# A change to a kernel

A Trainium2 kernel in Tile. Each change is traced through the code before it is run; then its result is given, and at the end why.

## The inputs

From the reference program:

~~~python
kernel_name = 'mk_gnn_preln_d1_gnn_r8_42dbf4'
_drawn_inputs = setup_inputs
def setup_inputs(seed: int=0):
    np.random.seed(seed)
    _w = jnp.asarray
    def _rec_inputs():
        import jax
        import jax.numpy as jnp
        _gk = jax.random.key(seed)
        x = -0.0003713 + 1 * jax.random.normal(jax.random.fold_in(_gk, 1), (12500, 128), jnp.float32)
        src = jax.random.randint(jax.random.fold_in(_gk, 2), (200000,), 0, 12500, jnp.int32)
        dst = jax.random.randint(jax.random.fold_in(_gk, 3), (200000,), 0, 12500, jnp.int32)
        _o = jnp.argsort(dst, stable=True)
        src = src[_o]
        dst = dst[_o]
        edge_weight = jax.random.uniform(jax.random.fold_in(_gk, 12), (200000,), jnp.float32, 0.0, 0.999999)
        return (x, src, dst, edge_weight)
    x, src, dst, edge_weight = _rec_inputs()
    def _L0_gnn_setup():
        import jax
        import jax.numpy as jnp
        import numpy as np
        N = 12500
        D = 128
        M = 200000
        TOPK = 16
        DECAY_LAMBDA = 1.0
        key = jax.random.key(seed)
        ks = jax.random.split(key, 7)
        scale = 1.0 / np.sqrt(D)
        return {'node_feats': jax.random.normal(ks[0], (N, D), jnp.float32), 'edge_index': jax.random.randint(ks[1], (2, M), 0, N, dtype=jnp.int64), 'edge_dt': jax.random.uniform(ks[2], (M,), jnp.float32), 'W_self': jax.random.normal(ks[3], (D, D), jnp.float32) * scale, 'W_msg': jax.random.normal(ks[4], (D, D), jnp.float32) * scale, 'W_Q': jax.random.normal(ks[5], (D, D), jnp.float32) * scale, 'W_K': jax.random.normal(ks[6], (D, D), jnp.float32) * scale}
    _L0_gnn_all = _L0_gnn_setup()
    _L0_gnn_in = {k: v for k, v in _L0_gnn_all.items() if k in ('W_self', 'W_msg', 'W_Q', 'W_K')}
    del _L0_gnn_all
    return {'x': x, 'src': src, 'dst': dst, 'edge_weight': edge_weight, 'L0_gnn_W_self': _L0_gnn_in['W_self'], 'L0_gnn_W_msg': _L0_gnn_in['W_msg'], 'L0_gnn_W_Q': _L0_gnn_in['W_Q'], 'L0_gnn_W_K': _L0_gnn_in['W_K']}
def setup_inputs(seed=0):
    import zlib
    import numpy as np
    out = dict(_drawn_inputs(seed))
    spreads = {}
    factors = {}
    for name, (base, spread) in spreads.items():
        noise = np.random.default_rng([zlib.crc32(name.encode()), seed]).standard_normal(out[name].shape)
        drawn = base * np.exp(spread * noise) if base else spread * noise
        out[name] = jnp.asarray(drawn.astype(out[name].dtype))
    for name, factor in factors.items():
        out[name] = (out[name] * factor).astype(out[name].dtype)
    return out
~~~

## The kernel

This version passes the check below. Parts that the changes do not touch are left out, as marked.

~~~python
import math
from contextlib import ExitStack
import concourse.bass as bass
import concourse.tile as tile
from concourse import mybir
from concourse.bass import ds
from concourse.masks import make_identity
from concourse._compat import with_exitstack
F32 = mybir.dt.float32
BF16 = mybir.dt.bfloat16
I32 = mybir.dt.int32
U32 = mybir.dt.uint32
U8 = mybir.dt.uint8
AF = mybir.ActivationFunctionType
OP = mybir.AluOpType
AX = mybir.AxisListType
SP = mybir.EngineType.SP
ACT = mybir.EngineType.Activation
PSUM = bass.MemoryType.PSUM
P = 128
TOPK = 16
EPS = 1e-5
NEG = -(2.0 ** 120)
FLOOR = -(2.0 ** 119)
GC = 12
NQ = 4
QC = GC // NQ
QN = P // NQ
SQ = 32
HALO = 64
QE = QC * P
HW = QE + HALO
WB = -(-HW // P)
CPR = 14
GPR = 2
MID = QN // 2 - 1
BIG = 2.0 ** 110
CUT = -(2.0 ** 75)
LOW = -(2.0 ** 126)
LEAST, MOST = 2.0 ** -30, 4.0
RAW = 6
XRUN = 5
HB = 9
QB = 4
LATE = 11
FIRST_OFF, FIRST_COLS = 15, 11
ACT_COLS = (10, 6, 10, 10, 18)
DVE_COLS = (10, 11, 11, 11, 11, 11, 9)
TABLE_AT = 105440
SG = 2
AHEAD = 6
BN = 512
BT = BN // P
REACH = 64
MQ = REACH + QN // 2
MA = 2 * REACH + QN
def largest_divisor(n, most):
    return max(d for d in range(1, most + 1) if n % d == 0)
def bc(ap, n):
    return ap.unsqueeze(2).to_broadcast([ap.shape[0], ap.shape[1], n])
def upper(ap):
    return ap.bitcast(BF16).rearrange("p (n two) -> p n two", two=2)[:, :, 1]
# ... lines 63 to 75 left out
):
    nc = tc.nc
    N, D = x.shape
    (M,) = src.shape
    assert D == P and N >= BN and M < 1 << 24
    NT = -(-N // P)
    LAST = N - (NT - 1) * P
    CH = -(-M // P)
    G = -(-CH // GC)
    U = NQ * G
    NL = N * QE // M
    assert NL * M == N * QE
    NB = -(-N // BN)
    assert (CH - GC * (G - 1)) % QC == 0
    UV = -(-M // QE)
    RW = CPR * P
    RR = -(-CH // CPR)
    RF = M // RW
    REM = M - RF * RW
    assert RR <= P and RF > 1 and (REM == 0 or REM >= P)
    CW = max(GC * (G + 1), RR * CPR)
    DW = GPR * GC * P
    DR = -(-G // GPR)
    DL = HALO + DW + P
    DF = M // DW
    DK = DF if M > DF * DW else DF - 1
    NW = GPR * NQ
    assert DR <= P and DK > 1 and DK * DW + P <= M and DK == DR - 1
    RG, FG = 4, 2
    assert DR * GPR % RG == 0
    const = ctx.enter_context(tc.tile_pool(name="const", bufs=1))
    dram = ctx.enter_context(tc.tile_pool(name="dram", bufs=1, space=bass.MemoryType.DRAM))
    psum = ctx.enter_context(tc.tile_pool(name="psum", bufs=1, space=PSUM))
    h_tab = dram.tile([N, D], F32, name="h_tab")
    m_rows = dram.tile([DR * GPR, NQ * 2 * HW], BF16, name="m_rows")
    h_edges = dram.tile([M, D], F32, name="h_edges")
    d_tab = dram.tile([RR * RW], F32, name="d_tab")
    a_tab = dram.tile([RR * RW], I32, name="a_tab")
    def bank(tag, bufs):
        return psum.tile([P, 512], F32, tag=tag, bufs=bufs, name=tag)
    ident = const.tile([P, P], F32, name="ident")
    ones = const.tile([P, 1], F32, name="ones")
    nvec = const.tile([P, 1], F32, name="nvec")
    nmod = const.tile([P, 1], F32, name="nmod")
    apart = const.tile([2 * NQ + 1, P], BF16, name="apart")
    rels = [const.tile([2 * NQ + 1, RG * HW], BF16, name=f"rels{i}") for i in range(2)]
    qh = [const.tile([P, NQ * QN], F32, name=f"qh{i}") for i in range(QB)]
    wt = [const.tile([P, WB * P], F32, name=f"wt{i}") for i in range(2)]
    wT = [const.tile([P, WB * P], F32, name=f"wT{i}") for i in range(2)]
    acc = [psum.tile([P, 2, P], F32, name=f"acc{k}") for k in range(2)]
    a_qk = const.tile([P, P], F32, name="a_qk")
    wselfT = const.tile([P, P], F32, name="wselfT")
    wmsgT = const.tile([P, P], F32, name="wmsgT")
    idx_all = const.tile([P, CW], I32, name="idx_all")
    row_i = const.tile([1, U], I32, name="row_i")
    any_i = const.tile([1, 1], I32, name="any_i")
    uns = const.tile([1, 1], F32, name="uns")
    rows_pool = ctx.enter_context(tc.tile_pool(name="rows", bufs=1))
    own = [min(GC, CH - GC * g) for g in range(G)]
    per_pass = sum(ACT_COLS) + sum(DVE_COLS)
    off = [0] * G
    for n, g in enumerate(range(FIRST_OFF, G - LATE)):
        off[g] = (n + 1) * per_pass // P - n * per_pass // P
        assert own[g] == GC and off[g] < QC
    in_turn = [(g, k) for g in range(G) for k in range(P * off[g])]
    begins = {g: FIRST_COLS + n // per_pass for n, (g, k) in enumerate(in_turn) if k == 0}
    for n, (g, k) in enumerate(in_turn):
        assert FIRST_COLS + n // per_pass <= g - 3
    T = [{} for _ in range(G)]
    def gather(g, j0, j1, index, table=h_tab):
        if j0 == 0:
            T[g]["hs"] = rows_pool.tile([P, GC, D], F32, name="hs", bufs=HB)
        for j in range(j0, j1):
            d = nc.gpsimd.indirect_dma_start(
                out=T[g]["hs"][:, j, :], out_offset=None, in_=table[0:N, :],
                in_offset=bass.IndirectOffsetOnAxis(ap=index(j), axis=0))
        return d
    AT_ONCE = 32
    SYNC = mybir.DependencyInfo(mybir.DependencyClass.Sync, mybir.DependencyReason.DATA)
    pe = {}
    def gathers_begun(gs, table, after=None):
        for g in gs:
            d = gather(g, 0, 1, lambda j: idx_all[:, GC * g + j:GC * g + j + 1], table)
            if after is not None:
                tc.add_manual_dep(d.ins, after.ins.name, SYNC, reason="behind a step of x's norms")
            gather(g, 1, own[g], lambda j: idx_all[:, GC * g + j:GC * g + j + 1], table)
    def mm(*args, **how):
        pe["last"] = nc.tensor.matmul(*args, **how)
    def turn(*args):
        pe["last"] = nc.tensor.transpose(*args)
    def gather_next(g):
        gather(g, 0, own[g] - off[g], lambda j: idx_all[:, GC * g + j:GC * g + j + 1])
    def row_stats(pool, rows, n, name, between=lambda: None):
        st = pool.tile([rows.shape[0], n, 6], F32, bufs=1, name=f"st{name}")
        for t in range(n):
            if t == 3:
                between()
            nc.vector.bn_stats(st[:, t, :], rows[:, t, :])
        (m0, v0), (m1, v1) = ((st[:, :, k], st[:, :, k + 1]) for k in (1, 4))
        sm = pool.tile([rows.shape[0], n], F32, bufs=1, name=f"sm{name}")
        dm = pool.tile([rows.shape[0], n], F32, bufs=1, name=f"dm{name}")
        rs = pool.tile([rows.shape[0], n], F32, bufs=1, name=f"rs{name}")
        nc.vector.tensor_sub(dm, m0, m1)
        nc.vector.tensor_add(sm, m0, m1)
        nc.vector.scalar_tensor_tensor(dm, dm, D / 4.0, dm, op0=OP.mult, op1=OP.mult)
        nc.vector.tensor_add(rs, v0, v1)
        nc.vector.tensor_add(rs, rs, dm)
        nc.vector.tensor_scalar(rs, rs, 1.0 / D, EPS, op0=OP.mult, op1=OP.add)
        nc.scalar.sqrt(rs, rs)
        return rs, sm
    norms = []
    def normed(rows, n0, n1, rs, sm):
        if n0 == 0:
            nc.vector.reciprocal(rs, rs)
            nc.vector.scalar_tensor_tensor(sm, sm, -0.5, rs, op0=OP.mult, op1=OP.mult)
        for t in range(n0, n1):
            norms.append(nc.scalar.activation(rows[:, t, :], rows[:, t, :], AF.Relu, bias=sm[:, t:t + 1],
                                              scale=rs[:, t:t + 1]))
    def raw_stats(g):
        T[g]["raw"] = row_stats(rows_pool, T[g]["hs"], own[g], f"r{g % 2}")
    def raw_normed(g):
        normed(T[g]["hs"], 0, own[g], *T[g]["raw"])
    B = [{} for _ in range(NB)]
    tiles_of = lambda b: -(-(min(N, BN * (b + 1)) - BN * b) // P)
    def block_loaded(into, table, b):
        n = min(N, BN * (b + 1)) - BN * b
        full = n // P
        if full:
            nc.sync.dma_start(into[:, 0:full, :],
                              table[BN * b:BN * b + P * full, :].rearrange("(t p) d -> p t d", p=P))
        if n > P * full:
            nc.sync.dma_start(into[0:n - P * full, full, :], table[BN * b + P * full:BN * b + n, :])
    def load_h(b, table=h_tab):
        B[b]["hb"] = hb = rows_pool.tile([P, BT, D], F32, name="hb", bufs=2)
        if BN * (b + 1) > N:
            nc.vector.memset(hb, 0.0)
        block_loaded(hb, table, b)
    later = []
    order = ctx.enter_context(ExitStack())
    order.enter_context(tc.manual_schedule())
    HP = largest_divisor(N, P)
    HT = N // HP
# ... lines 218 to 224 left out
    with tc.tile_pool(name="edges", bufs=1) as ep, ExitStack() as stage:
        prep = stage.enter_context(tc.tile_pool(name="prep", bufs=1))
        src_r = ep.tile([RR, RW], I32, name="src_r")
        dst_r = ep.tile([DR, DL], I32, name="dst_r")
        ew_r = ep.tile([RR, RW], F32, name="ew_r")
        m_r = ep.tile([DR, NW, 2, HW], BF16, name="m_r")
        b_i = ep.tile([1, U], I32, name="b_i")
        bad = ep.tile([P, 4], F32, name="bad")
        row = ep.tile([1, 2, U + 1], F32, name="row")
        line = ep.tile([1, UV], F32, name="line")
        ws = [ep.tile([P, P], F32, name=f"w{k}_sb") for k in range(4)]
        def sixteens(a, b):
            m = b - (b - a) % 16
            return [(p, q) for p, q in ((a, m), (m, b)) if p < q]
        def load_rows(t, a):
            for p0, p1 in sixteens(0, RF):
                nc.sync.dma_start(t[p0:p1, 0:RW], a[p0 * RW:p1 * RW].rearrange("(p c) -> p c", c=RW))
            if REM:
                nc.sync.dma_start(t[RF:RF + 1, 0:REM], a[RF * RW:M].rearrange("(p c) -> p c", p=1))
                nc.sync.dma_start(t[RF:RF + 1, REM:RW], a[0:RW - REM].rearrange("(p c) -> p c", p=1))
        def to_columns(rows, lo, put):
            for j0 in range(0, CPR, 4):
                j1 = min(j0 + 4, CPR)
                pt = bank("t", 2)
                for j in range(j0, j1):
                    nc.tensor.transpose(pt[:, (j - j0) * RR:(j - j0 + 1) * RR],
                                        rows[:, lo + j * P:lo + (j + 1) * P], ident[0:RR, 0:RR])
                put(lambda t: t[:, j0:j1, :],
                    pt[:, 0:(j1 - j0) * RR].rearrange("e (j p) -> e j p", p=RR))
        first_i = ep.tile([P, AHEAD], I32, name="first_i")
# ... lines 255 to 262 left out
        nc.gpsimd.iota(line, pattern=[[NL, UV]], base=0, channel_multiplier=0,
                       allow_small_or_imprecise_dtypes=True)
        def load_dst():
            nc.sync.dma_start(dst_r[0:1, HALO:DL], dst[0:DW + P].rearrange("(p c) -> p c", p=1))
            for p0, p1 in sixteens(1, DK):
                nc.sync.dma_start(dst_r[p0:p1, :],
                                  bass.AP(dst.tensor, dst.offset + p0 * DW - HALO, [[DW, p1 - p0], [1, DL]]))
            nc.sync.dma_start(dst_r[DK:DK + 1, 0:HALO + M - DK * DW],
                              dst[DK * DW - HALO:M].rearrange("(p c) -> p c", p=1))
        xs, t = [], 0
        for i, n in enumerate(sizes):
            xg = prep.tile([HP, n, D], F32, name=f"xg{i}")
# ... lines 275 to 301 left out
        def finish(i):
            t0, n, xg = xs[i]
            normed(xg, 0, n, *stat[i])
            for a, b in cuts:
                nc.sync.dma_start(by_part(h_tab)[a:b, t0:t0 + n, :], xg[a:b])
            for node, g in pace.items():
                if t0 <= node < t0 + n:
                    gathers_begun((g,), x, norms[node])
        pace = {5: 1, 35: 2, 68: 3, 92: 4}
        first, count = row[:, 0, 0:U], row[:, 1, 0:U]
        side = ep.tile([P, NQ + 1], F32, name="side")
        lane = ep.tile([P, NQ], F32, name="lane")
        form = ep.tile([P, 2 * NQ + 1], F32, name="form")
        dst_f = dst_r.bitcast(F32)
        near = m_r[:, :, 0, :]
        def lanes_made():
# ... lines 318 to 327 left out
            mid = ep.tile([P, 1], F32, name="mid")
# ... lines 329 to 333 left out
        def firsts_made():
            nc.vector.tensor_scalar(row[:, 0, 1:UV], b_i[:, 1:UV], 1.0, None, op0=OP.add)
            nc.vector.tensor_sub(count, row[:, 0, 1:U + 1], first)
            nc.vector.tensor_copy(row_i, first)
            nc.vector.tensor_sub(line, row[:, 0, 0:UV], line)
        def nears_begun():
            gathers_begun((5,), x, nc.scalar.copy(dst_f, dst_r))
            for w in range(NW):
                c = HALO + QE * w
                nc.vector.tensor_scalar(near[:, w, :], dst_f[:, c:c + HW], dst_f[:, c - 1:c], float(MID + 1),
                                        op0=OP.subtract, op1=OP.subtract)
        def nears_made():
            nc.vector.tensor_scalar(near, near, -float(MID + 1), float(MID + 1), op0=OP.max, op1=OP.min)
        ahead = {1: lanes_made, 2: firsts_made}
        def between(i):
            if i in ahead:
                ahead[i]()
            finish(i)
# ... lines 352 to 384 left out
        FP = 512
        fell = ep.tile([DR, DW // FP], F32, name="fell")
        drops = ep.tile([DR, DW], BF16, name="drops")
# ... lines 388 to 393 left out
        spill = ep.tile([DR, NW], F32, name="spill")
# ... lines 395 to 399 left out
        ends = ep.tile([RR, 2], F32, name="ends")
# ... lines 401 to 405 left out
        flags = ep.tile([1, 4], F32, name="flags")
        nc.vector.tensor_reduce(flags[:, 0:1], count, axis=AX.X, op=OP.max)
        nc.vector.tensor_scalar(flags[:, 0:1], flags[:, 0:1], float(QN - 1), None, op0=OP.is_gt)
        nc.vector.tensor_tensor(line, line, line, op=OP.mult)
# ... lines 410 to 412 left out
        badc = rows_pool.tile([P, 4], F32, name="badc")
        nc.vector.tensor_copy(badc, bad)
    def all_checked():
        pb = bank("t", 2)
        nc.tensor.matmul(pb[0:1, 0:4], lhsT=ones, rhs=badc, start=True, stop=True)
        total = rows_pool.tile([1, 1], F32, name="total")
        nc.vector.tensor_reduce(total, pb[0:1, 0:4], axis=AX.X, op=OP.add)
        nc.vector.tensor_scalar(any_i, total, 1.0, None, op0=OP.min)
        nc.vector.tensor_scalar(uns, pb[0:1, 1:2], 1.0, None, op0=OP.min)
    later += [all_checked]
    def to_out(pool, po, hT_cols, agg, rden, x_t):
        agn = pool.tile([P, D], F32, name="agn")
        nc.scalar.activation(agn, agg, AF.Copy, scale=rden)
        nc.tensor.transpose(po[:, 0:P], agn, ident)
        aggT = pool.tile([P, P], F32, name="aggT")
        nc.scalar.copy(aggT, po[:, 0:P])
        nc.tensor.matmul(po[:, P:2 * P], lhsT=hT_cols, rhs=wselfT, start=True, stop=False)
        nc.tensor.matmul(po[:, P:2 * P], lhsT=aggT, rhs=wmsgT, start=False, stop=True)
        o = pool.tile([P, D], F32, name="o")
        nc.vector.scalar_tensor_tensor(o, po[:, P:2 * P], 0.0, x_t, op0=OP.max, op1=OP.add)
        return o
    def softmax_rest(pool, v16):
        top = pool.tile([P, 1], F32, name="top")
        nc.vector.tensor_scalar(top, v16[:, 0:1], FLOOR, None, op0=OP.max)
        nm = pool.tile([P, 1], F32, name="nm")
        nc.vector.tensor_scalar(nm, top, -1.0, None, op0=OP.mult)
        e16 = pool.tile([P, TOPK], F32, name="e16")
        den = pool.tile([P, 1], F32, name="den")
        nc.scalar.activation(e16, v16, AF.Exp, bias=nm, accum_out=den)
        rden = pool.tile([P, 1], F32, name="rden")
        nc.vector.tensor_scalar(rden, den, 0.25, None, op0=OP.max)
        nc.vector.reciprocal(rden, rden)
        return top, e16, rden
    with tc.tile_pool(name="win", bufs=2) as win:
        starts = {}
        table = win.tile([P, NB * BN], F32, name="table", bufs=1)
        def behind(d, product):
            if product is not None:
                tc.add_manual_dep(d.ins, product.ins.name, SYNC, reason="behind the last of some products")
        def starts_known(g):
            n = min(SG, G - g)
            valid = min(NQ * n, UV - NQ * g)
            _, found = nc.values_load_multi_w_load_instructions(
                row_i[0:1, NQ * g:NQ * g + valid], engines=[ACT], min_val=0, max_val=N,
                skip_runtime_bounds_check_because="nodes' numbers")
            for k, st in enumerate(found):
                starts[NQ * g + k] = st
        def at_window(u, base, cols):
            st = nc.s_assert_within(starts[u] - base, 0, cols - QN, skip_runtime_bounds_check_because="told by line")
            return ds(st, QN)
        windows = lambda g: own[g] // QC
        def h_turned(b):
            B[b]["ph"] = po = bank("o", 2)
            for t in range(tiles_of(b)):
                turn(po[:, t * P:(t + 1) * P], B[b]["hb"][:, t, :], ident)
        def h_out(b, by=None):
            n = tiles_of(b) * P
            B[b]["hT"] = table[:, BN * b:BN * b + BN]
            (by or nc.scalar.copy)(B[b]["hT"][:, 0:n], B[b]["ph"][:, 0:n])
        def q_made(b):
            n = tiles_of(b) * P
            B[b]["pq"] = po = bank("o", 2)
            mm(po[:, 0:n], lhsT=a_qk, rhs=B[b]["hT"][:, 0:n], start=True, stop=True)
        def q_window(b):
            if "q" not in B[b]:
                B[b]["q"] = win.tile([P, MQ + BN + MQ], F32, name="qw", bufs=4)
            return B[b]["q"]
        def q_out(b):
            n = tiles_of(b) * P
            po = B[b]["pq"]
            nc.scalar.copy(q_window(b)[:, MQ:MQ + n], po[:, 0:n])
            if b:
                nc.scalar.copy(q_window(b - 1)[:, MQ + BN:], po[:, 0:MQ])
            if b + 1 < NB:
                nc.scalar.copy(q_window(b + 1)[:, 0:MQ], po[:, BN - MQ:BN])
        def placed(g):
            if g % SG == 0:
                starts_known(g)
            for h in range(windows(g)):
                u = NQ * g + h
                b = (NL * u + QN // 2) // BN
                d = nc.scalar.copy(qh[g % QB][:, QN * h:QN * (h + 1)],
                                   B[b]["q"][:, at_window(u, BN * b - MQ, MQ + BN + MQ)])
                if h == 0 and g >= QB:
                    behind(d, T[g - QB]["scored"])
            T[g]["placed"] = d
        def load_faded(g0):
            into = win.tile([P, FG, HW], F32, name="faded")
            n = min(FG, G - g0)
            for g in range(g0, g0 + n):
                T[g]["faded"] = into[:, g - g0, :]
            whole = [k for k in range(n) if windows(g0 + k) == NQ]
            for k in [k for k in range(n) if k not in whole]:
                g = g0 + k
                nc.sync.dma_start(into[0:QN * windows(g), k, :],
                                  bass.AP(d_tab.tensor, d_tab.offset + GC * P * g, [[QE, windows(g)], [0, QN], [1, HW]]))
                nc.sync.dma_start(into[QN * windows(g):, k, :],
                                  bass.AP(d_tab.tensor, d_tab.offset + GC * P * g, [[0, P - QN * windows(g)], [1, HW]]))
            for h in range(NQ if whole else 0):
                nc.sync.dma_start(into[QN * h:QN * (h + 1), 0:len(whole), :],
                                  bass.AP(d_tab.tensor, d_tab.offset + GC * P * g0 + QE * h,
                                          [[0, QN], [GC * P, len(whole)], [1, HW]]))
        def load_rels(g):
            if g % RG == 0:
                d = nc.sync.dma_start(rels[g // RG % 2][0:2 * NQ, :].rearrange("k (g c) -> k g c", g=RG),
                                  m_rows[g:g + RG, :].rearrange("g (k c) -> k g c", k=2 * NQ))
                if g >= 2 * RG:
                    behind(d, T[g - RG - 1]["scored"])
            if g % FG == 0:
                load_faded(g)
        def numbers_loaded(g):
            T[g]["numbers"] = t = win.tile([1, P * off[g]], I32, name="numbers", bufs=3)
            T[g]["cols"] = win.tile([P, P * off[g]], F32, name="cols", bufs=5)
            e = (GC * (g + 1) - off[g]) * P
            nc.sync.dma_start(t, a_tab[e:e + P * off[g]].rearrange("(o p) -> o p", o=1))
        def at_byte(st):
            return nc.s_assert_within(st - TABLE_AT, 0, 4 * (N - 1),
                                      skip_runtime_bounds_check_because="four times a node's number")
        class Stream:
            def __init__(self, engine, copy, first, ns):
                self.engine, self.copy, self.first, self.ns = engine, copy, first, ns
                self.known = []
            def begin(self, i):
                n = (i - FIRST_COLS) * per_pass + self.first
                self.left = in_turn[n:n + sum(self.ns)] if n >= 0 else []
            def know(self, slot):
                mine, self.left = self.left[:self.ns[slot]], self.left[self.ns[slot]:]
                for g in sorted({g for g, k in mine}):
                    ks = [k for h, k in mine if h == g]
                    _, found = nc.values_load_multi_w_load_instructions(
                        T[g]["numbers"][0:1, ks[0]:ks[-1] + 1], engines=[self.engine], min_val=TABLE_AT,
                        max_val=TABLE_AT + 4 * (N - 1), skip_runtime_bounds_check_because="made of nodes' numbers")
                    self.known += [(g, k, st) for k, st in zip(ks, found)]
            def take(self, n=None):
                mine = self.known[:n]
                self.known = self.known[len(mine):]
                for g, k, st in mine:
                    self.copy(T[g]["cols"].bitcast(U8)[:, 4 * k:4 * k + 4], table.bitcast(U8)[:, ds(at_byte(st), 4)])
            def both(self, slot):
                self.know(slot)
                self.take()
        on_act = Stream(ACT, nc.scalar.copy, 0, ACT_COLS)
        on_dve = Stream(mybir.EngineType.DVE, nc.vector.tensor_copy, sum(ACT_COLS), DVE_COLS)
        def turned_begun(g):
            if "hdT" not in T[g]:
                T[g]["hdT"] = win.tile([P, GC * P], F32, name="hdT", bufs=3)
                if g == G - 1:
                    assert own[g] < GC
                    nc.vector.memset(T[g]["hdT"][:, own[g] * P:own[g] * P + HALO], 0.0)
        def edges_by_turns(g, c, m=4, by=None):
            gathered = own[g] - off[g]
            n = min(m, gathered - c)
            columned = off[g] and c + m >= own[g]
            if n > 0:
                turned_begun(g)
                pt = bank("t", 2)
                for j in range(n):
                    turn(pt[:, j * P:(j + 1) * P], T[g]["hs"][:, c + j, :], ident)
                if columned:
                    for j in range(off[g]):
                        turn(pt[:, (n + j) * P:(n + j + 1) * P], T[g]["cols"][:, j * P:(j + 1) * P], ident)
                out = by or (nc.vector.tensor_copy if c == 0 else nc.scalar.copy)
                T[g]["turned"] = out(T[g]["hdT"][:, c * P:(c + n) * P], pt[:, 0:n * P])
                if c == 0:
                    T[g]["first"] = T[g]["turned"]
                if columned:
                    T[g]["rows"] = win.tile([P, P * off[g]], F32, name="rows", bufs=4)
                    nc.vector.tensor_copy(T[g]["rows"], pt[:, n * P:(n + off[g]) * P])
                if g == 1 and c + n == GC:
                    gathers_begun((RAW + 2,), h_tab, T[g]["turned"])
        def pieces(g, h):
            a, b = QE * h, QE * (h + 1)
            cut = P * (own[g] - off[g])
            if b < P * own[g] or g == G - 1:
                out = [(0, T[g]["hdT"][:, a:b + HALO])]
            elif off[g]:
                out = [(0, T[g]["hdT"][:, a:cut])] if a < cut else []
                out += [(cut - a, T[g]["cols"]), (QE, T[g + 1]["hdT"][:, 0:HALO])]
            else:
                out = [(0, T[g]["hdT"][:, a:b]), (QE, T[g + 1]["hdT"][:, 0:HALO])]
            return out
        def scores(g, *hs):
            if 0 in hs:
                T[g]["ps"] = bank("s", 2)
            ps = T[g]["ps"]
            for h in hs:
                if h == 0:
                    mm(ps[:, 0:HW], lhsT=apart, rhs=rels[g // RG % 2][:, HW * (g % RG):HW * (g % RG + 1)],
                       start=True, stop=True)
                    for what in ("placed", "turned"):
                        behind(pe["last"], T[g].get(what))
                    if NQ - 1 in hs and g + 1 < G:
                        behind(pe["last"], T[g + 1].get("first"))
                if h < windows(g):
# ... lines 607 to 610 left out
        def searched(g):
            best_begun(g)
            first_out(g)
            exps(g)
            second(g)
            second_out(g)
            weights(g)
            one_over_sum(g)
        def best_begun(g, stream=None):
            T[g]["s"] = s = win.tile([P, HW], F32, name="s", bufs=1)
            T[g]["v16"] = v16 = win.tile([P, TOPK], F32, name="v16")
            T[g]["nm"] = nm = win.tile([P, 1], F32, name="nm")
            nc.vector.tensor_tensor(s, T[g]["ps"][:, 0:HW], T[g]["faded"], op=OP.mult)
            if stream:
                stream.both(0)
            nc.vector.max(v16[:, 0:8], s)
            if stream:
                stream.both(1)
            nc.vector.tensor_scalar(nm, v16[:, 0:1], CUT, -1.0, op0=OP.max, op1=OP.mult)
        def first_out(g):
            T[g]["rest"] = rest = win.tile([P, HW], F32, name="rest", bufs=1)
            nc.vector.match_replace(rest, T[g]["v16"][:, 0:8], T[g]["s"], LOW)
        def second(g):
            nc.vector.max(T[g]["v16"][:, 8:16], T[g]["rest"])
        def second_out(g):
            nc.vector.match_replace(T[g]["rest"], T[g]["v16"][:, 8:16], T[g]["rest"], LOW)
        def exps(g):
            ps = T[g]["ps"][:, 0:HW]
            nc.scalar.activation(ps, T[g]["s"], AF.Exp, bias=T[g]["nm"])
        def weights(g):
            T[g]["den"] = den = win.tile([P, 1], F32, name="den")
            nc.vector.scalar_tensor_tensor(wt[g % 2][:, 0:HW], T[g]["rest"], LOW, T[g]["ps"][:, 0:HW],
                                           op0=OP.is_equal, op1=OP.mult, accum_out=den)
        def one_over_sum(g):
            T[g]["rden"] = rden = win.tile([P, 1], F32, name="rden", bufs=8)
            nc.vector.tensor_scalar(rden, T[g]["den"], 0.25, None, op0=OP.max)
            nc.vector.reciprocal(rden, rden)
        def weights_turned(g):
            T[g]["pw"] = pw = bank("t", 2)
            for k in range(WB):
                turn(pw[:, k * P:(k + 1) * P], wt[g % 2][:, k * P:(k + 1) * P], ident)
        def weights_out(g):
            of = lambda t, order: t.rearrange(f"p ({order} n) -> p k q n", n=QN, k=WB)
            nc.scalar.copy(of(wT[g % 2], "q k"), of(T[g]["pw"], "k q"))
        def sums(g):
            pa, n = acc[g % 2][:, 0, :], windows(g)
            full = [QC + (QC * (h + 1) < own[g] or g + 1 < G) for h in range(n)]
            shared = [h for h in range(0, n - 1, 2) if full[h] > QC]
            begun = [h in shared or h - 1 in shared for h in range(n)]
            parts = [(h, QC) for h in shared]
            parts += [(h, k) for k in range(QC + 1) for h in range(n)
                      if k < full[h] and not (h in shared and k == QC) and not (h - 1 in shared and k == 0)]
            for i, (h, k) in enumerate(parts):
                j = QC * h + k
                rows = T[g]["hs"][:, j, :] if j < own[g] else T[g + 1]["hs"][:, 0, :]
                if own[g] - off[g] <= j < own[g]:
                    at = D * (j - (own[g] - off[g]))
                    rows = T[g]["rows"][:, at:at + D]
                wide = 2 if i < len(shared) else 1
                c = WB * QN * h + QN * k
                mm(pa[QN * h:QN * (h + wide), :], lhsT=wT[g % 2][:, c:c + QN * wide], rhs=rows,
                   start=wide == 2 or not begun[h], stop=True, skip_group_check=True)
                begun[h] = True
            T[g]["summed"] = pe["last"]
            if HB <= g + HB < G:
                gather_next(g + HB)
        def means(g):
            means_begun(g)
            means_turned(g)
        def means_begun(g):
            n = QN * windows(g)
            T[g]["mean"] = mean = win.tile([P, D], F32, name="mean")
            d = nc.scalar.activation(mean[0:n, :], acc[g % 2][0:n, 0, :], AF.Copy, scale=T[g]["rden"][0:n, :])
            behind(d, T[g]["summed"])
        def means_turned(g):
            n = QN * windows(g)
            turn(acc[g % 2][:, 1, 0:n], T[g]["mean"][0:n, :], ident[0:n, 0:n])
            T[g]["mean_turned"] = pe["last"]
        def sums_out(g, between=lambda: None):
            for h in range(windows(g)):
                between()
                u = NQ * g + h
                for b in range(NB):
                    if BN * b - REACH - QN < NL * u < BN * (b + 1) + REACH:
                        if "sum" not in B[b]:
                            B[b]["sum"] = win.tile([P, MA + BN + MA], F32, name="sum", bufs=3)
                            if b == NB - 1:
                                nc.vector.memset(B[b]["sum"], 0.0)
                        d = nc.scalar.copy(B[b]["sum"][:, at_window(u, BN * b - MA, MA + BN + MA)],
                                       acc[g % 2][:, 1, QN * h:QN * (h + 1)])
        def load_x(b):
            B[b]["x"] = xb = win.tile([P, BT, D], F32, name="xb")
            if BN * (b + 1) > N:
                nc.vector.memset(xb, 0.0)
            block_loaded(xb, x, b)
        def products(b):
            B[b]["po"] = po = bank("o", 2)
            for t in range(tiles_of(b)):
                c = slice(t * P, (t + 1) * P)
                mm(po[:, c], lhsT=B[b]["hT"][:, c], rhs=wselfT, start=True, stop=False)
                mm(po[:, c], lhsT=B[b]["sum"][:, MA + t * P:MA + (t + 1) * P], rhs=wmsgT, start=False, stop=True)
        def output(b):
            n = tiles_of(b)
            B[b]["o"] = o = win.tile([P, BT, D], F32, name="o")
            nc.vector.scalar_tensor_tensor(o[:, 0:n, :], B[b]["po"][:, 0:n * P].rearrange("p (t d) -> p t d", d=D), 0.0,
                                           B[b]["x"][:, 0:n, :], op0=OP.max, op1=OP.add)
        def store(b):
            o = B[b]["stored"] = B[b]["o"]
            n = min(N, BN * (b + 1)) - BN * b
            full = n // P
            if full:
                nc.sync.dma_start(out[BN * b:BN * b + P * full, :].rearrange("(t p) d -> p t d", p=P), o[:, 0:full, :])
            if n > P * full:
                nc.sync.dma_start(out[BN * b + P * full:BN * b + n, :], o[0:n - P * full, full, :])
        def at(g, stage, *args):
            if 0 <= g < G:
                stage(g, *args)
        need_q = [-(-(BN * b - REACH - QN + 1 - NL * (NQ - 1)) // (NL * NQ)) for b in range(NB)]
        full_at = [min(G, -(-(BN * (b + 1) + REACH) // (NL * NQ))) - 1 for b in range(NB)]
        def blocks(stage, when, i):
            for b in range(NB):
                if when[b] == i:
                    stage(b)
# ... lines 734 to 738 left out
        in_pass = lambda i: range(2 * i + 3, min(2 * i + 5, NB)) if i >= -1 else range(0)
        for b in in_pass(-1):
            load_h(b)
        END = G - LATE - 1
        done = {"means": [], "out": []}
        def some_means(i, g):
            while len(done["out"]) < g - 1:
                some_out(i, len(done["out"]))
            means(g)
            done["means"].append(i)
        def some_out(i, g, between=lambda: None):
            sums_out(g, between)
            done["out"].append(i)
        for i in range(-2, END + 1):
            more = i < END
            if i + 2 >= FG:
                at(i + 2, load_rels)
            for g, n in begins.items():
                if n == i + 1:
                    numbers_loaded(g)
            on_act.begin(i)
            on_dve.begin(i)
            for b in range(NB):
                if "o" in B[b] and "stored" not in B[b]:
                    store(b)
            if i >= 0:
                best_begun(i, on_dve)
                first_out(i)
                on_dve.both(2)
                exps(i)
            on_act.both(0)
            if i >= 1:
                sums(i - 1)
                means_begun(i - 1)
            on_act.both(1)
            blocks(q_out, [None] + need_q[1:], i + 3)
            if more:
# ... lines 776 to 797 left out
            if i >= 1:
                some_out(i, i - 1, lambda: on_act.take(ACT_COLS[4] // NQ))
            on_act.take()
            if more:
                edges_by_turns(i + 2, 8, by=nc.vector.tensor_copy)
            on_dve.both(6)
            for b in in_pass(i):
                h_turned(b)
                h_out(b, nc.vector.tensor_copy)
            for b in in_pass(i + 1):
                if "hb" not in B[b]:
                    load_h(b)
            blocks(q_made, [None] + need_q[1:], i + 5)
            for b in range(NB):
                if "po" in B[b] and "o" not in B[b] and B[b]["made"] < i:
                    output(b)
                if "po" not in B[b] and full_at[b] < len(done["out"]):
                    load_x(b)
                    products(b)
                    B[b]["made"] = i
            if 0 <= i + 3 - 2 and i + 3 < RAW and i + 3 >= 2:
                raw_stats(i + 3)
                raw_normed(i + 3)
# ... lines 821 to 823 left out
        def written(g):
            for b in range(NB):
                if full_at[b] <= g:
                    for key, stage in (("x", load_x), ("po", products), ("o", output), ("stored", store)):
                        if key not in B[b]:
                            stage(b)
# ... lines 830 to 833 left out
        def begun(g):
            edges_by_turns(g, 0, 1)
        begun(END + 2)
        for g in range(END + 2, G):
            p, i, r = g - 1, g - 2, g - 2
            at(g, load_rels)
            for b in range(NB):
                if full_at[b] <= p and "x" not in B[b]:
                    load_x(b)
            early = g < G - 2
            if r > END:
                weights_turned(r)
            if r > END:
                weights_out(r)
            blocks(q_out, [None] + need_q[1:], i + 3)
            if p == END + 1:
                placed(p)
            if g == G - 1:
# ... lines 852 to 854 left out
            if g == G - 1:
                scores(g, *range(NQ))
            if r - 1 > END:
                means(r - 1)
            if r > END:
                sums(r)
            if r - 1 > END:
                sums_out(r - 1)
            if early:
                placed(g)
            searched(p)
            if g < G - 1:
                edges_by_turns(g, 1, 3, by=nc.scalar.copy)
            if r - 1 > END:
# ... lines 869 to 871 left out
            if g < G - 1:
                if not early:
                    placed(g)
                begun(g + 1)
# ... lines 876 to 878 left out
        sums_out(r)
        searched(g)
        weights_turned(p)
        weights_out(p)
# ... lines 883 to 892 left out
    assert not later
    order.close()
    GR = 4
    GP = largest_divisor(M // GR, P)
    GE = GR * GP
    NCHUNK = M // GE
    NB = NT + 1
    assert NCHUNK * GE == M and NB <= P
    with tc.tile_pool(name="gen", bufs=1) as gen, tc.If(nc.values_load(
            any_i[0:1, 0:1], min_val=0, max_val=1,
            skip_runtime_bounds_check_because="0 or 1") > 0):
        iot = gen.tile([P, TOPK + GE], F32, name="iot")
        nc.gpsimd.iota(iot, pattern=[[1, TOPK + GE]], base=0, channel_multiplier=0,
                       allow_small_or_imprecise_dtypes=True)
        cand = gen.tile([P, TOPK + GE], F32, name="cand")
        csrc = gen.tile([P, TOPK + GE], F32, name="csrc")
        v16 = gen.tile([P, TOPK], F32, name="v16g")
        gT = gen.tile([P, P], F32, name="gTg")
        hTt = gen.tile([P, P], F32, name="hTt")
        nid_t = gen.tile([P, 1], F32, name="nid_t")
        rows_i = gen.tile([1, 3, NT], I32, name="rows_i")
        nid_g = gen.tile([P, NT], F32, name="nid_g")
# ... lines 915 to 919 left out
        CP = largest_divisor(M, P)
        all_i = gen.tile([CP, M // CP], I32, name="gall_i")
        nc.sync.dma_start(all_i, dst.rearrange("(p c) -> p c", p=CP))
        all_f = gen.tile([CP, M // CP], F32, name="gall_f")
        nc.vector.tensor_copy(all_f, all_i)
        less = all_i.bitcast(F32)
        count = gen.tile([CP, NB], F32, name="gcount")
# ... lines 927 to 931 left out
        row = gen.tile([1, 4, NT + 1], F32, name="grow")
# ... lines 933 to 943 left out
        nc.vector.tensor_copy(rows_i[:, 2, :], chi)
        def named_rows(put, numbers, n):
            for e in range(0, n, AT_ONCE):
                f = min(e + AT_ONCE, n)
                _, found = nc.values_load_multi_w_load_instructions(
                    numbers[0:1, e:f], engines=[SP], min_val=0, max_val=N - 1,
                    skip_runtime_bounds_check_because="nodes' numbers")
                for k, st in enumerate(found):
                    nc.sync.dma_start(put(e + k), h_tab[ds(st, 1), :])
        with tc.For_i(0, M // GP, 1) as c:
            e_1 = gen.tile([1, GP], I32, name="ge_1")
            nc.sync.dma_start(e_1, src[ds(c * GP, GP)].rearrange("(o p) -> o p", o=1))
            r_1 = gen.tile([GP, D], F32, name="gr_1")
            named_rows(lambda e: r_1[e:e + 1, :], e_1, GP)
            nc.sync.dma_start(h_edges[ds(c * GP, GP), :], r_1)
        def chunk(k):
            k = nc.s_assert_within(k, 0, NCHUNK - 1,
                                   skip_runtime_bounds_check_because="the loop ends at NCHUNK or before")
            e_w = gen.tile([GR, GP], F32, name="ge_w")
            nc.sync.dma_start(e_w, ew[ds(k * GE, GE)].rearrange("(c p) -> c p", p=GP))
            dstb = gen.tile([P, GE], I32, name="gdstb")
            nc.sync.dma_start(dstb, dst[ds(k * GE, GE)].partition_broadcast(P))
            srcb = gen.tile([P, GE], I32, name="gsrcb")
# ... lines 967 to 969 left out
            dec = gen.tile([GP, GR], F32, name="gdec")
            nc.scalar.activation(dec, pe[0:GP, 64:64 + GR], AF.Exp, scale=-1.0)
            hs = gen.tile([GP, GR, D], F32, name="ghs")
# ... lines 973 to 977 left out
            hdT = gen.tile([P, GE], F32, name="ghdT")
# ... lines 979 to 981 left out
            mask = gen.tile([P, GE], BF16, name="gmask")
# ... lines 983 to 985 left out
            at = gen.tile([P, TOPK], U32, name="gat")
            rest = gen.tile([P, TOPK + GE], F32, name="grest")
# ... lines 988 to 992 left out
            at_f = gen.tile([P, TOPK], F32, name="gat_f")
            nc.vector.tensor_copy(at_f, at)
            new = gen.tile([P, TOPK], F32, name="gnew")
# ... lines 996 to 999 left out
            nc.vector.tensor_copy(csrc[:, 0:TOPK], new)
        def known(field, T, most, engines=None):
            more = {} if engines is None else {"engines": engines}
            return nc.values_load(rows_i[0:1, field, ds(T, 1)], min_val=0, max_val=most,
                                  skip_runtime_bounds_check_because="clamped above", **more)
        with tc.For_i(0, NT, 1) as T:
            n0 = known(0, T, N - P)
            nc.vector.tensor_copy(nid_t, nid_g[:, ds(T, 1)])
            h_r = gen.tile([P, D], F32, name="gh_r")
            nc.sync.dma_start(h_r, h_tab[ds(n0, P), :])
            x_t = gen.tile([P, D], F32, name="gx_t")
# ... lines 1011 to 1022 left out
            agg = gen.tile([P, D], F32, name="gagg")
            nc.vector.memset(agg, 0.0)
            with tc.For_i(0, TOPK, 1) as j:
                pick = gen.tile([P, 2], F32, name="gpick")
# ... lines 1027 to 1030 left out
                idx = gen.tile([1, P], I32, name="gidx16")
                nc.vector.tensor_copy(idx, pj[0:1, 0:P])
                hj = gen.tile([P, D], F32, name="ghj")
# ... lines 1034 to 1037 left out
_INS = ["x", "src", "dst", "edge_weight", "L0_gnn_W_self", "L0_gnn_W_msg", "L0_gnn_W_Q", "L0_gnn_W_K"]
def kernel(**inputs):
# ... lines 1040 to 1046 left out
    for name in _INS:
        a = _np.ascontiguousarray(inputs[name])
        arrays[f"in_{name}_dram"] = a
        args.append(nc.dram_tensor(f"in_{name}_dram", a.shape, _mybir.dt.from_np(a.dtype), kind="ExternalInput").ap())
    shape = arrays["in_x_dram"].shape
    args.append(nc.dram_tensor("out_0_dram", shape, F32, kind="ExternalOutput").ap())
# ... lines 1053 to 1057 left out
~~~

## The check

Each version is built for the chip and then run in the instruction-level simulator with its race detector on. The run must end, and the outputs must be finite and agree with the reference within bounds. A version can fail by a data race, a semaphore race, a deadlock, NaN or inf, wrong values, a read of memory that it has not written, or a refusal by the build. The simulator fills memory that was never written with NaN and refuses most reads of bytes that still belong to an earlier tile. Tile gives a tile its slot at its first write; tiles of one tag take their slots in the order in which the code first writes them, while other ready work may be reordered; a deadlock over slots is found when the kernel is built. The race detector takes semaphore waits and drains, with what follows from them, as order. Queue order serves between TensorE's matmuls and transposes, except in the row-tile case below; on another engine it does not order a compute instruction's write after an earlier compute instruction's read, whatever the distance. It also counts as data races, when nothing orders them, two engines on one PSUM bank and 32-partition quadrant, reads included; two matmuls from different row tiles of one tiling mode into one bank and quadrant; and two Pool instructions in which different Q7 cores both read or both write the same 16 partitions, the cores being counted from each operand's start partition. A wait on an engine's compute instruction covers its earlier compute instructions. Most reads of SBUF or PSUM bytes last written under another tensor's name are refused, padding included.

## Change 1, to the kernel above

~~~diff
--- before.py
+++ after.py
@@ -43,9 +43,11 @@
 HB = 9
 QB = 4
 LATE = 11
-FIRST_OFF, FIRST_COLS = 15, 11
-ACT_COLS = (10, 6, 10, 10, 18)
-DVE_COLS = (10, 11, 11, 11, 11, 11, 9)
+FIRST_OFF, FIRST_COLS = 9, 5
+SP_ROWS, FIRST_ROWS = 16, 5
+PER = 4
+ACT_COLS = (12, 8, 12, 12, 26)
+DVE_COLS = (12, 13, 13, 13, 13, 13, 13)
 TABLE_AT = 105440
 SG = 2
 AHEAD = 6
@@ -134,13 +136,18 @@
     own = [min(GC, CH - GC * g) for g in range(G)]
     per_pass = sum(ACT_COLS) + sum(DVE_COLS)
     off = [0] * G
-    for n, g in enumerate(range(FIRST_OFF, G - LATE)):
+    for n, g in enumerate(range(FIRST_OFF, G - 1)):
         off[g] = (n + 1) * per_pass // P - n * per_pass // P
         assert own[g] == GC and off[g] < QC
     in_turn = [(g, k) for g in range(G) for k in range(P * off[g])]
     begins = {g: FIRST_COLS + n // per_pass for n, (g, k) in enumerate(in_turn) if k == 0}
     for n, (g, k) in enumerate(in_turn):
         assert FIRST_COLS + n // per_pass <= g - 3
+    by_row = [0] * G
+    for g in range(FIRST_OFF, G - LATE):
+        by_row[g] = (g + 1 - FIRST_OFF) * SP_ROWS // P - (g - FIRST_OFF) * SP_ROWS // P
+    rows_in_turn = [(g, k) for g in range(G) for k in range(P * by_row[g])]
+    gathered_of = [own[g] - off[g] - by_row[g] for g in range(G)]
     T = [{} for _ in range(G)]
     def gather(g, j0, j1, index, table=h_tab):
         if j0 == 0:
@@ -164,7 +171,7 @@
     def turn(*args):
         pe["last"] = nc.tensor.transpose(*args)
     def gather_next(g):
-        gather(g, 0, own[g] - off[g], lambda j: idx_all[:, GC * g + j:GC * g + j + 1])
+        gather(g, 0, gathered_of[g], lambda j: idx_all[:, GC * g + j:GC * g + j + 1])
     def row_stats(pool, rows, n, name, between=lambda: None):
         st = pool.tile([rows.shape[0], n, 6], F32, bufs=1, name=f"st{name}")
         for t in range(n):
@@ -469,6 +476,8 @@
             n = tiles_of(b) * P
             B[b]["hT"] = table[:, BN * b:BN * b + BN]
             (by or nc.scalar.copy)(B[b]["hT"][:, 0:n], B[b]["ph"][:, 0:n])
+            if n < BN:
+                nc.vector.memset(B[b]["hT"][:, n:], 0.0)
         def q_made(b):
             n = tiles_of(b) * P
             B[b]["pq"] = po = bank("o", 2)
@@ -521,7 +530,7 @@
             if g % FG == 0:
                 load_faded(g)
         def numbers_loaded(g):
-            T[g]["numbers"] = t = win.tile([1, P * off[g]], I32, name="numbers", bufs=3)
+            T[g]["numbers"] = t = win.tile([1, P * off[g]], I32, name="numbers", bufs=2)
             T[g]["cols"] = win.tile([P, P * off[g]], F32, name="cols", bufs=5)
             e = (GC * (g + 1) - off[g]) * P
             nc.sync.dma_start(t, a_tab[e:e + P * off[g]].rearrange("(o p) -> o p", o=1))
@@ -559,15 +568,38 @@
                 if g == G - 1:
                     assert own[g] < GC
                     nc.vector.memset(T[g]["hdT"][:, own[g] * P:own[g] * P + HALO], 0.0)
+        def rows_of(g, j):
+            if j < gathered_of[g]:
+                return T[g]["hs"][:, j, :]
+            if j < own[g] - off[g]:
+                return T[g]["by_row"]
+            at = D * (j - (own[g] - off[g]))
+            return T[g]["rows"][:, at:at + D]
+        def row_numbers_loaded(g):
+            T[g]["row_numbers"] = t = win.tile([1, P], I32, name="row_numbers", bufs=1)
+            T[g]["by_row"] = win.tile([P, D], F32, name="by_row", bufs=2)
+            e = (GC * g + gathered_of[g]) * P
+            nc.sync.dma_start(t, src[e:e + P].rearrange("(o p) -> o p", o=1))
+        def rows_fetched(i):
+            n = (i - FIRST_ROWS) * SP_ROWS
+            mine = rows_in_turn[n:n + SP_ROWS] if n >= 0 else []
+            for g in sorted({g for g, k in mine}):
+                ks = [k for h, k in mine if h == g]
+                if ks[0] == 0:
+                    row_numbers_loaded(g)
+                _, found = nc.values_load_multi_w_load_instructions(
+                    T[g]["row_numbers"][0:1, ks[0]:ks[-1] + 1], engines=[SP], min_val=0, max_val=N - 1,
+                    skip_runtime_bounds_check_because="nodes' numbers")
+                for k, st in zip(ks, found):
+                    nc.sync.dma_start(T[g]["by_row"][k:k + 1, :], h_tab[ds(st, 1), :])
         def edges_by_turns(g, c, m=4, by=None):
-            gathered = own[g] - off[g]
-            n = min(m, gathered - c)
+            n = min(m, own[g] - off[g] - c)
             columned = off[g] and c + m >= own[g]
             if n > 0:
                 turned_begun(g)
                 pt = bank("t", 2)
                 for j in range(n):
-                    turn(pt[:, j * P:(j + 1) * P], T[g]["hs"][:, c + j, :], ident)
+                    turn(pt[:, j * P:(j + 1) * P], rows_of(g, c + j), ident)
                 if columned:
                     for j in range(off[g]):
                         turn(pt[:, (n + j) * P:(n + j + 1) * P], T[g]["cols"][:, j * P:(j + 1) * P], ident)
@@ -608,13 +640,18 @@
                         mm(ps[QN * h:QN * (h + 1), c:c + these.shape[1]], lhsT=qh[g % QB][:, QN * h:QN * (h + 1)],
                            rhs=these, start=False, stop=True, skip_group_check=True)
                     T[g]["scored"] = pe["last"]
-        def searched(g):
-            best_begun(g)
+        def searched(g, stream=None):
+            behind_it = (lambda slot: stream.both(slot)) if stream else (lambda slot: None)
+            best_begun(g, stream)
             first_out(g)
+            behind_it(2)
             exps(g)
             second(g)
+            behind_it(3)
             second_out(g)
+            behind_it(4)
             weights(g)
+            behind_it(5)
             one_over_sum(g)
         def best_begun(g, stream=None):
             T[g]["s"] = s = win.tile([P, HW], F32, name="s", bufs=1)
@@ -662,10 +699,7 @@
                       if k < full[h] and not (h in shared and k == QC) and not (h - 1 in shared and k == 0)]
             for i, (h, k) in enumerate(parts):
                 j = QC * h + k
-                rows = T[g]["hs"][:, j, :] if j < own[g] else T[g + 1]["hs"][:, 0, :]
-                if own[g] - off[g] <= j < own[g]:
-                    at = D * (j - (own[g] - off[g]))
-                    rows = T[g]["rows"][:, at:at + D]
+                rows = rows_of(g, j) if j < own[g] else rows_of(g + 1, 0)
                 wide = 2 if i < len(shared) else 1
                 c = WB * QN * h + QN * k
                 mm(pa[QN * h:QN * (h + wide), :], lhsT=wT[g % 2][:, c:c + QN * wide], rhs=rows,
@@ -736,8 +770,8 @@
         h_out(0)
         q_made(0)
         q_out(0)
-        in_pass = lambda i: range(2 * i + 3, min(2 * i + 5, NB)) if i >= -1 else range(0)
-        for b in in_pass(-1):
+        in_pass = lambda i: range(PER * i + PER + 1, min(PER * (i + 2) + 1, NB)) if i >= -1 else range(0)
+        for b in (1, 2):
             load_h(b)
         END = G - LATE - 1
         done = {"means": [], "out": []}
@@ -761,6 +795,7 @@
             for b in range(NB):
                 if "o" in B[b] and "stored" not in B[b]:
                     store(b)
+            rows_fetched(i)
             if i >= 0:
                 best_begun(i, on_dve)
                 first_out(i)
@@ -804,9 +839,8 @@
             for b in in_pass(i):
                 h_turned(b)
                 h_out(b, nc.vector.tensor_copy)
-            for b in in_pass(i + 1):
-                if "hb" not in B[b]:
-                    load_h(b)
+                if b + 2 < NB:
+                    load_h(b + 2)
             blocks(q_made, [None] + need_q[1:], i + 5)
             for b in range(NB):
                 if "po" in B[b] and "o" not in B[b] and B[b]["made"] < i:
@@ -841,13 +875,20 @@
                 if full_at[b] <= p and "x" not in B[b]:
                     load_x(b)
             early = g < G - 2
+            for c, n in begins.items():
+                if n == p and p > END + 1:
+                    numbers_loaded(c)
+            on_act.begin(p - 1 if p > END + 1 else -2)
+            on_dve.begin(p - 1 if p > END + 1 else -2)
             if r > END:
                 weights_turned(r)
             if r > END:
                 weights_out(r)
+            on_act.both(0)
             blocks(q_out, [None] + need_q[1:], i + 3)
             if p == END + 1:
                 placed(p)
+            on_act.both(1)
             if g == G - 1:
                 placed(g)
                 edges_by_turns(g, 1, 3, by=nc.scalar.copy)
@@ -862,13 +903,17 @@
                 sums_out(r - 1)
             if early:
                 placed(g)
-            searched(p)
+            on_act.both(2)
+            searched(p, on_dve)
             if g < G - 1:
                 edges_by_turns(g, 1, 3, by=nc.scalar.copy)
+            on_act.both(3)
             if r - 1 > END:
                 written(r - 1)
             blocks(q_made, [None] + need_q[1:], i + 5)
             edges_by_turns(g, 4, by=nc.scalar.copy)
+            on_act.both(4)
+            on_dve.both(6)
             if g < G - 1:
                 if not early:
                     placed(g)
@@ -890,7 +935,7 @@
         means(g)
         sums_out(g)
         written(g)
-    assert not later
+    assert not later and not on_act.known and not on_dve.known
     order.close()
     GR = 4
     GP = largest_divisor(M // GR, P)
~~~

### Trace

1. Hunks in order.
 - Constants: `FIRST_OFF, FIRST_COLS = 9, 5`, new `SP_ROWS, FIRST_ROWS, PER`, larger `ACT_COLS` and `DVE_COLS`.
 - `off` runs to G-1; new lists `by_row`, `rows_in_turn`, `gathered_of`.
 - `gather_next` gathers `gathered_of[g]` columns.
 - `h_out` zeroes the tail of the last block of `table` (DVE).
 - `numbers` goes from 3 to 2 bufs; `numbers`, `cols` and `rows` may be 256 wide.
 - `rows_of`, `row_numbers_loaded`, `rows_fetched`: new tags `row_numbers` (1) and `by_row` (2), single-row DMAs on SP.
 - `edges_by_turns` and `sums` read through `rows_of`; `searched` takes a stream.
 - `in_pass` does four blocks a pass, with `load_h(b + 2)`; bank tag "o" and tag `hb` touched.
 - The tail loop runs both streams; the final assert is extended.

2. Sizes: CH=1563, G=131, own[130]=3, QC=3, QE=384, HW=448, NL=24, NB=25, END=119. ACT_COLS sum to 70 and DVE_COLS to 90, so per_pass=160. `off` from g=9 repeats 1,1,1,2, and 2 < QC=3. Column counts begin at 0 (g9), 128 (g10), 256 (g11), 384 (g12), 640 (g13). The assert gives 5<=6, 6<=7, 7<=8, 8<=9; the last is g=129, n up to 19327, pass 125<=126. It holds.

3. Is `table` complete by pass 5, when any node may be read? `in_pass(i)` is 4i+5..4i+8: blocks 1..4 at i=-1, 21..24 at i=4, cut at NB=25. `h_out` of 24 is in pass 4, after which columns begin. Block 24 has 2 tiles, and the new memset writes columns 256..511 in fp32 SBUF, which DVE may do. The copies in pass 5 come later in code and, by their runtime offset, may read any node's column of `table`, so Tile orders ACT behind DVE's copies in `h_out`.

4. `hb` has two slots. `load_h` of 1 and 2 comes first; `load_h(b + 2)` follows `h_turned(b)`, the last reader of slot b. Each b from 3 to 24 is loaded exactly once. Bank "o": `q_made(1)` at i=-1 is held until `q_out` at i=1, leaving one bank for h_turned(5..8). Each is emptied by `h_out` on DVE in the same loop trip, so the chain advances on one bank. `products(0)` needs full_at=5 outputs, so it comes after pass 4.

5. Row fetches: `by_row` is 1 when (g-8)*16 crosses a multiple of 128, at g=16, 24, ..., 112. Group 16 takes passes 5..12, group 24 takes 13..20, group 112 takes 101..108. First reader: `edges_by_turns(16, 8)` in pass 14. Last reader: `sums(16)` in pass 17. `by_row` of group 32 starts in pass 21 on the slot of 16. `row_numbers` with one slot is read through pass 12 and rewritten in pass 13. All 128 partitions of `by_row` are written by `T[g]["by_row"][k:k + 1, :]`, so nothing is read unwritten.

6. Which edge goes where? For g=16, off=2, by_row=1, gathered_of=9: hs holds 0..8, by_row is column 9 with e=(12*16+9)*128, cols start at (12*17-2)*128. These match `rows_of`: j=9 gives by_row, j=10 and 11 give rows[0:128] and rows[128:256]. In the c=8 trip n=min(4, 2)=2 plus two columned turns fill four 128-wide parts of one 512-wide bank. Unwritten hs columns are never named. `pieces` with off=2 has cut=1280: 128 + 256 + halo at 384; the pieces for h=2 end at 1216, below cut.

7. `cols`, five slots: group g+5 starts no earlier than pass g. `best_begun(g)` reads the finished scores at the start of pass g, so the scores readers of group g precede it. Example: g14 starts in pass 9 on the slot of g9. `rows`, four slots: written in pass g-2, read by `sums(g)` in pass g+1; the slot of g-4 was read in pass g-3. Both hold.

8. `numbers`, two slots, is the sharp one. Loads: i=4 g9, g10; i=5 g11; i=6 g12; i=8 g13, g14. g11 takes the slot of g9, whose reads lie later in pass 5 (DVE slot 4 holds columns 121..133 of the pass). g14 takes the slot of g12, read through column 639, the end of DVE slot 6 in pass 8. So SP's load stands in code before its slot's last readers. Do those readers need SP work queued behind it?

9. In pass 8 the copies need `numbers` of g12 (loaded in pass 6), `table`, and DVE work whose loads, faded and rels, were issued at earlier passes or by `at(i + 2, load_rels)`, which stands before `numbers_loaded`. Stores and row fetches behind the load feed later passes; outputs follow `on_dve.both(6)`. SP waits, DVE and ACT proceed, the slot frees: a stall rather than a cycle. It relies on the scheduler leaving other engines' ready work moving while the load waits.

10. The same in the tail, where DVE also runs `written`. Pass 120 (g=122) is the long wait until `on_dve.both(6)`; r-1=119 is not > END, so `written` is skipped. Pass 121 waits for at most DVE slot 4, inside `searched`. Pass 124 loads g129 onto the slot of g127, last read in pass 123, already free. `load_x` stands before `numbers_loaded`; x of block 22 was loaded at p=123. No cycle appears.

11. Tail coverage: pass 120 runs at p=121 and pass 125 at p=126; later `begin` gives an empty list. At p=120 begin(-2) gives a negative n and []. ACT 70 and DVE 58 of the last 128 columns end in pass 125, so both `known` lists are empty. In pass 119 the middle slots lie in the left-out lines after `if more:`; whether any is skipped there cannot be seen.

12. Space in `win`, bytes per partition, `table` taken at 105440: table 51200, qw 10752, faded 7168, cols 5120, numbers 2048, hdT 18432, rows 4096, s and rest 3584, mean 1024, sum 9984, xb and o 8192, row_numbers 512, by_row 1024, small tiles about 512. The end is about 229088 of 229376 (224 KiB). The Trainium skill on SBUF also counts 16 KiB of descriptor scratch; the old sum, about 222432, already exceeds 208 KiB above zero, so that scratch has to sit below 105440. The fit is tight, by about 288 bytes; a third `numbers` buffer would not fit.

13. Operands and registers: single-row DMAs go h_tab to SBUF on SP; PE reads by_row and rows from SBUF. At most 26 ACT values are loaded together beside `starts`; SP elsewhere loads 32. If TABLE_AT stops matching the address, `at_byte` still subtracts it, so values stay right.

14. Weighing: no unordered or unwritten access was found. The riskiest new access is the `numbers` write in a slot whose readers come later in code, closed by those readers depending on nothing behind it on SP. Behind that rank a slot deadlock at build, then a skipped slot in pass 119, then space. The forecast is a pass.

Verdict before the run: it passes the check (chance of passing: 69 in 100).

### Result

The version passed the check. It also gave the right result on a Trainium2 chip.

## Why change 1 passed

A near version deadlocked:

~~~text
DeadlockException: Deadlock detected!
Tile hb_2116 (needed by I-2117, InstMemset from kernel.py::218) is waiting for a slot of tag 'hb' (without tag= or offset=, a tile's tag is its name) of pool 'rows' (bufs=2); all of that tag's slots are held by hb_2112, hb_2114.
Tile hs_3046 (needed by I-3049, InstDMACopy from kernel.py::156) is waiting for a slot of tag 'hs' (without tag= or offset=, a tile's tag is its name) of pool 'rows' (bufs=9); all of that tag's slots are held by hs_1087, hs_1328, hs_1533, hs_1701, hs_1854, hs_1993, hs_2358, hs_827, hs_911.
If the tiles on a line above must be live at the same time, raise bufs= for their tag or give some of them another tag.
[cut]
~~~

From that version to this one:

~~~diff
--- before.py
+++ after.py
@@ -44,7 +44,7 @@
 QB = 4
 LATE = 11
-FIRST_OFF, FIRST_COLS = 10, 6
-SP_ROWS, FIRST_ROWS = 16, 6
-PER = 3
+FIRST_OFF, FIRST_COLS = 9, 5
+SP_ROWS, FIRST_ROWS = 16, 5
+PER = 4
 ACT_COLS = (12, 8, 12, 12, 26)
 DVE_COLS = (12, 13, 13, 13, 13, 13, 13)
@@ -477,4 +477,6 @@
             B[b]["hT"] = table[:, BN * b:BN * b + BN]
             (by or nc.scalar.copy)(B[b]["hT"][:, 0:n], B[b]["ph"][:, 0:n])
+            if n < BN:
+                nc.vector.memset(B[b]["hT"][:, n:], 0.0)
         def q_made(b):
             n = tiles_of(b) * P
@@ -770,5 +772,5 @@
         q_out(0)
         in_pass = lambda i: range(PER * i + PER + 1, min(PER * (i + 2) + 1, NB)) if i >= -1 else range(0)
-        for b in in_pass(-1):
+        for b in (1, 2):
             load_h(b)
         END = G - LATE - 1
@@ -838,7 +840,6 @@
                 h_turned(b)
                 h_out(b, nc.vector.tensor_copy)
-            for b in in_pass(i + 1):
-                if "hb" not in B[b]:
-                    load_h(b)
+                if b + 2 < NB:
+                    load_h(b + 2)
             blocks(q_made, [None] + need_q[1:], i + 5)
             for b in range(NB):
~~~

The place most easily broken is the two-slot tag `hb`. A block keeps its slot until `h_turned(b)`, on TensorE, has read it. Now `load_h(b + 2)` stands after `h_turned(b)` and `h_out(b, nc.vector.tensor_copy)` in the same trip, so the reader that frees the slot precedes the new writer. The two loads before the loop fill two slots.

The near version had PER=3 and loaded all of `in_pass(i + 1)` together, turning the blocks only a pass later. At the end of pass 5 it loads blocks 22, 23 and 24. The last has `BN * (b + 1) > N`, so its first write is `nc.vector.memset(hb, 0.0)`. The message shows this: `hb_2116`, needed by an InstMemset, waits while `hb_2112` and `hb_2114` hold both slots. Likely the memset blocks VectorE, since the code runs inside `tc.manual_schedule()`, where each engine issues its instructions in the written order. Pass 6's `best_begun` and searching would then sit behind it, and TensorE's turn of group 6's weights, which seems to stand ahead of `h_turned(22)` in the left-out lines, would need them; pass 6's own `sums(5)` would not. The waiting `hs_3046` is likely downstream: sums free gathered rows.

The rule, from the message and the order of the code, is that live tiles of a tag must not exceed its slots while the reader that frees one waits behind the new writer. `numbers` at two bufs and the `win` total also held.

The trace in hindsight. The forecast was right. Step 4 decided it: `load_h(b + 2)` follows `h_turned(b)`. It did not mention that block 24's first write is a VectorE memset, which makes the order critical, and step 14 ranked `numbers` as the main risk instead. One false count, in step 4: "products(0) needs full_at=5 outputs". The test is `full_at[b] < len(done["out"])`, so six outputs are needed, reached in pass 6; the conclusion that it comes after pass 4 stands. Step 9 rested on a guess about the scheduler, step 11 on left-out lines, and step 12 on a guess about where the scratch lies. The pass settles that `numbers` with two slots builds, that the streams empty before the final assert, and that `win` fits.

To carry over. When a change loads several tiles of one tag ahead, count the live tiles against its slots and check that each slot's last reader precedes the next first write or does not wait behind it. Look especially at an edge block whose first write is a memset on a compute engine.
